# A change to a kernel

A Trainium2 kernel in raw Bass. Each change is traced through the code before it is run; then its result is given, and at the end why.

## The inputs

From the reference program:

~~~python
kernel_name = 'mk_adaln_d1_jaxref_r8_02bd31'
~~~

The reference program's inputs, by name, type and shape:

~~~text
L0_attn_x: float32 [8, 512, 128]
L0_attn_Wq: float32 [128, 128]
L0_attn_Wk: float32 [128, 128]
L0_attn_Wv: float32 [128, 256]
L0_attn_Wg: float32 [128, 256]
L0_attn_gk_w1: float32 [128, 16]
L0_attn_gk_w2: float32 [16, 128]
L0_attn_gk_b: float32 [128]
L0_attn_Wo: float32 [256, 128]
L0_attn_rms_w: float32 [64]
L0_ffn_router_w: float32 [8, 128]
L0_ffn_w1: float32 [8, 512, 128]
L0_ffn_w2: float32 [8, 128, 512]
L0_c: float32 [8, 128]
L0_wmod: float32 [128, 768]
~~~

## The kernel

This version passes the check below. Parts that the changes do not touch are left out, as marked.

~~~python
from contextlib import ExitStack
import numpy as np
import concourse.bass as bass
from concourse import mybir
F32 = mybir.dt.float32
F32R = mybir.dt.float32r
I32, U32 = mybir.dt.int32, mybir.dt.uint32
ALU = mybir.AluOpType
ACT = mybir.ActivationFunctionType
AX = mybir.AxisListType
P = 128
B, T, D = 8, 512, 128
H, HK, HV = 4, 32, 64
DK, DV = H * HK, H * HV
LR = 16
C = T // P
SUB = 32
NS = P // SUB
E, HID = 8, 512
KH = HID // P
HB = 2
KB = KH // HB
# ... lines 23 to 25 left out
N = B * T
TOP = 2
BT = 256
BH = BT // P
REG = N + BT
SPARE = E * REG
# ... lines 32 to 42 stand in the diff
RW = D + 2
def build_program(nc, x, cT, wmod, wq, wk, wvg, gk_w1, gk_w2, gk_b, wo, rms_w, rwT, w1T, w2T, out):
    rows_dram = nc.dram_tensor("expert_rows", (ROWS, RW), F32, kind="Internal").ap()
    y_dram = nc.dram_tensor("expert_out", (TOP * N, D), F32, kind="Internal").ap()
    with ExitStack() as ctx:
        def sb(name, shape, dt=F32):
            return ctx.enter_context(nc.sbuf_tensor(name, shape, dt))
# ... lines 50 to 55 left out
        Id = sb("Id", [P, P])
        X = sb("X", [P, B, C, D])
        GBr = sb("GBr", [P, B, D])
        Count = sb("Count", [P, C + 1, E])
        PadP = sb("PadP", [P, 1])
        PadRow = sb("PadRow", [P, BH, RW])
# ... lines 62 to 73 stand in the diff
        Stage = sa("Stage", [P, 1, HID])
        Wmod = sa("Wmod", [P, MODS * D])
        CT = sa("CT", [P, B])
        Wq, Wk = sa("Wq", [P, DK]), sa("Wk", [P, DK])
# ... lines 78 to 90 left out
        Place = sa("Place", [P, B, TOP, C], I32)
# ... lines 92 to 97 left out
        Rows = [sa(f"Rows{u}", [P, 4, D]) for u in range(2)]
        St6 = sa("St6", [P, 2, C, 6])
        Pad = sa("Pad", [P, 1])
        MV = sa("MV", [P, 2, C, 2])
# ... lines 102 to 108 stand in the diff
        Cum = sa("Cum", [P, C, NS, SUB])
        ExpQ = sa("ExpQ", [P, 2, T])
        ExpB = sa("ExpB", [P, T])
        Decay = sa("Decay", [P, C])
        KT = sa("KT", [P, C, NS, P])
        KE = sa("KE", [P, C, P])
        QE = sa("QE", [P, T])
        WoR = QE[:, 0:2 * D].rearrange("p (j d) -> p j d", j=2)
        QB = sa("QB", [P, H, T])
        QS = sa("QS", [P, T])
        VG = sa("VG", [P, C, DV])
        Sg = [sa(f"Sg{u}", [P, C, DV]) for u in range(2)]
        KEt = sa("KEt", [P, 3, P])
        PT = [sa(f"PT{i}", [P, H, P]) for i in range(2)]
        S = [sa(f"S{c}", [P, DV]) for c in range(3)]
# ... lines 124 to 126 left out
        Ms = sa("Ms", [P, 2, C * H])
        OT = sa("OT", [P, 2, T])
        Sq = OT[:].rearrange("p j t -> p (j t)").rearrange("p (c v) -> p c v", c=C)
        At = Stmp[:].rearrange("p a v -> p (a v)").rearrange("p (c d) -> p c d", c=C)
# ... lines 131 to 137 stand in the diff
        Pick = sa("Pick", [P, 2, TOP, C, E])
        Slot = sa("Slot", [P, TOP, C])
        SlotI = [sa(f"SlotI{u}", [P, TOP, C], U32) for u in range(2)]
        R1 = sa("R1", [P, 4, C])
        Nb = sa("Nb", [P, 4, E])
        NbI = sa("NbI", [P, 2, E], I32)
        Le = Stage[:].rearrange("p a n -> p (a n)")[:, 0:2 * LATE * E].rearrange("p (a j e) -> p a j e", a=2, e=E)
        Bl = sa("Bl", [P, 4, LATE])
        NbE = sa("NbE", [P, 6, E])
        LeE = Stage[:].rearrange("p a n -> p (a n)")[:, 0:2 * EB * E].rearrange("p (a j e) -> p a j e", a=2, e=E)
        BlE = sa("BlE", [P, 4, EB])
        a_ctx.close()
# ... lines 150 to 166 stand in the diff
            if isinstance(value, int) and value <= 0:
                return
            eng.wait_ge(s[name], value)
        block = ctx.enter_context(nc.Block())
        def last(b):
            return isinstance(b, int) and b == B - 1
        def output_gate(eng, ops, b, u):
            wait(eng, "o_sb", 2 * b + 2)
            wait(eng, "sq", b + 1)
            wait(eng, "vg", C * b + C)
# ... lines 177 to 188 left out
        def pipeline(eng, order, drain, blocks, **piece):
            steps = [(word[:-2], int(word[-2:])) for word in order.split()]
            assert sorted(n for n, k in steps) == sorted(piece)
            ahead, behind = max(k for n, k in steps), -min(k for n, k in steps)
            def turn(t, parity):
# ... lines 194 to 206 left out
            done = [word.split(":") for word in drain.split() if ":" in word]
            assert sorted(rest) == sorted((name, int(b)) for name, b in done)
            for word in drain.split():
                if ":" in word:
                    name, b = word.split(":")
                    piece[name](int(b), int(b) % 2)
                else:
                    blocks(word)
# ... lines 215 to 223 stand in the diff
                    a(0, 0, 0)
                    a(1, 1, 0)
                    b(0, 0, 0)
# ... lines 227 to 245 stand in the diff
            eng.wait_ge(s[scaled], n + 1)
            ops.tensor_tensor(X[:, b, :, :], Y[:, b, 0, :, :], X[:, b, :, :], ALU.add).then_inc(s[done], 1)
        @block.sync
        def _(sp):
            xv = x.rearrange("b (c p) d -> p b c d", p=P)
            sp.dma_start(CT[:], cT).then_inc(s["c_in"], 16)
            sp.dma_start(X[:, 0, :, :], xv[:, 0, :, :]).then_inc(s["xin0"], 16)
            sp.dma_start(Wmod[:], wmod).then_inc(s["wmod_in"], 16)
            for dst, src in ((Wq, wq), (Wk, wk), (Wvg, wvg), (W1k, gk_w1), (W2k, gk_w2), (Gb, gk_b)):
                sp.dma_start(dst[:], src).then_inc(s["proj_in"], 16)
# ... lines 256 to 283 left out
            for e in range(E):
                at = sp.value_load(PadAt[0:1, e:e + 1], min_val=e * REG, max_val=e * REG + N)
                sp.dma_start(rows_dram[bass.ds(at, BT), :].rearrange("(j p) d -> p j d", p=P), pad).then_inc(s["pads"], 16)
            sp.wait_ge(s["pads"], 16 * (E + 1))
            for u in range(2):
                sp.wait_ge(s[f"scat{u}"], 16 * TOP * C * B // 2)
            sp.wait_ge(s["tab_row"], 2)
            with sp.Fori(0, LATE // RING) as i:
                for r in range(RING):
# ... lines 293 to 304 stand in the diff
                    sp.wait_ge(s["yfin_p"], POOL_OUT.index(b) + 1)
                else:
                    sp.wait_ge(s["yfin"], DVE_OUT.index(b) + 1)
                sp.dma_start(ov[:, b, :, :], X[:, b, :, :]).then_inc(s["out_dma"], 16)
            sp.wait_ge(s["out_dma"], 16 * B)
        @block.gpsimd
        def _(pool):
            nc.gpsimd.memset(Id[:], 0.0).then_inc(s["ident_a"], 1)
# ... lines 313 to 316 left out
            nc.gpsimd.memset(EpsC[:], EPS).then_inc(s["const"], 1)
            nc.gpsimd.memset(Ones[:], 1.0).then_inc(s["const"], 1)
            pool.wait_ge(s["ident_a"], 5)
            nc.gpsimd.affine_select(out=Id[:], in_=Id[:], compare_op=ALU.not_equal, fill=1.0, base=0,
                                    pattern=[[-1, P]], channel_multiplier=1).then_inc(s["ident"], 1)
            nc.gpsimd.affine_select(out=Causal[:], in_=Causal[:], compare_op=ALU.is_ge, fill=0.0, base=0,
                                    pattern=[[1, P]], channel_multiplier=-1).then_inc(s["const"], 1)
            nc.gpsimd.affine_select(out=Earlier[:], in_=Earlier[:], compare_op=ALU.is_gt, fill=0.0, base=0,
                                    pattern=[[1, P]], channel_multiplier=-1).then_inc(s["const"], 1)
# ... lines 326 to 332 stand in the diff
                           allow_small_or_imprecise_dtypes=True).then_inc(s["const"], 1)
            nc.gpsimd.memset(KT[:], 0.0).then_inc(s["const"], 1)
            nc.gpsimd.memset(Count[:], 0.0).then_inc(s["const"], 1)
            nc.gpsimd.memset(PadRow[:], 0.0).then_inc(s["padrow"], 1)
            pool.wait_ge(s["padrow"], 1)
            nc.gpsimd.iota(PadRow[:, :, D:D + 1].bitcast(I32), pattern=[[P, BH], [0, 1]], base=TOP * N,
                           channel_multiplier=1).then_inc(s["padrow"], 1)
# ... lines 340 to 343 left out
                nc.gpsimd.tensor_tensor(PadP[:], Id[:, 0:1], Id[:, 0:1], ALU.mult).then_inc(s["held"], 1)
# ... lines 345 to 354 left out
            def low_parts(b, u):
                wait(pool, "w_hi", b + 1)
                nc.gpsimd.tensor_tensor(W1[:, b, 1, :], Stage[:, 0, :], W1[:, b, 0, :].bitcast(F32), ALU.subtract).then_inc(s["w_lo"], 1)
# ... lines 358 to 360 left out
            def project(b, u):
                if not last(b):
                    add_attention(pool, nc.gpsimd, b)
            def rows(b, u):
# ... lines 365 to 371 stand in the diff
                wait(pool, "w01", b + 1)
                carry_wait()
                for k in range(TOP):
                    for c in range(C):
                        nc.gpsimd.indirect_dma_start(
# ... lines 377 to 384 stand in the diff
                        y_dram, bass.IndirectOffsetOnAxis(ap=Ids[r][:, half, 0:1], axis=0), YS[r][:, half, :], None,
# ... lines 386 to 394 stand in the diff
            pool.wait_ge(s["gb_row"], B)
            for n, b in enumerate(POOL_OUT):
                result(pool, nc.gpsimd, b, n, ("ysum_p", "ygb_p", "yfin_p"))
        @block.scalar
        def _(act):
            nc.scalar.preload_act_table_set("natural_log_exp_and_others")
            act.wait_ge(s["c_in"], 16)
            nc.scalar.activation(SC[:, 0, :], CT[:], ACT.Abs).then_inc(s["silu_act"], 1)
            act.wait_ge(s["silu_act"], 1)
# ... lines 404 to 420 left out
            def transpose(b, u):
                wait(act, "cols", 2)
                wait(act, "xT1", b + 1)
                nc.scalar.activation(HT[:], psT[:], ACT.Identity, scale=Cols[:, 1, bass.ds(b, 1)],
                                     bias=Cols[:, 0, bass.ds(b, 1)]).then_inc(s["hT"], 1)
# ... lines 426 to 497 left out
            def gb_rows(b, u):
                wait(act, "rows_fin", b + 1)
                nc.scalar.copy(GBr[:, b, :], Rows[u][:, 3, :]).then_inc(s["gb_row"], 1)
            def rms(b, u):
                wait(act, "ms", b + 1)
                nc.scalar.activation(Ms[:, 1, :], Ms[:, 0, :], ACT.Ln, scale=1.0 / HV, bias=EpsC[:]).then_inc(s["lnms"], 1)
                wait(act, "lnms", b + 1)
# ... lines 505 to 514 stand in the diff
            def b(j, r, turn):
                for n in range(HB):
                    k = slice(n * KB, (n + 1) * KB)
# ... lines 518 to 533 stand in the diff
                "p2_keysT+0 p1_norm+1 p2_rows+0 p2_weights+0 p1_transpose+1 "
                "p2_output01+0 p1_rank+1 p1_query+1 p3_norm-1 p1_gates+1 p1_keycopy+1 p1_loggates+1 "
                "p2_output23+0 p2_squares+0 p1_values01+1 p3_logits-1 p2_gbrow+0 p1_values23+1 p2_rms+0 "
# ... lines 537 to 544 stand in the diff
                     p1_starts=decays_start, p1_keys=keys,
                     p2_keysT=scores, p2_rows=modulation, p2_weights=state, p2_output01=part(output, 0),
                     p2_output23=part(output, 1), p2_squares=squares, p2_gbrow=gb_rows, p2_rms=rms,
                     p2_transpose0=part(output_transpose, 0), p2_transpose1=part(output_transpose, 1),
                     p3_norm=norm2, p3_logits=logits, p3_rank=rank)
            run_blocks(act, step)
        @block.vector
        def _(dve):
            v = nc.vector
            dve.wait_ge(s["silu_act"], 3)
            v.scalar_tensor_tensor(SC[:, 3, :], CT[:], 0.0, SC[:, 2, :], ALU.min, ALU.subtract).then_inc(s["silu_dve"], 1)
            dve.wait_ge(s["silu_act"], 4)
            v.tensor_tensor(SilC[:], CT[:], SC[:, 3, :], ALU.mult).then_inc(s["silu_dve"], 1)
# ... lines 558 to 657 left out
                v.tensor_scalar(sg, gates, 0.0, 2.0, ALU.is_ge, ALU.mult).then_inc(s["rows_ab"], 1)
                v.tensor_scalar(ab, gates, -1.0, None, ALU.mult).then_inc(s["rows_ab"], 1)
# ... lines 660 to 684 left out
            def rows(b, u):
                wait(dve, f"scat{u}", (b - u) * (16 * TOP * C // 2))
                v.tensor_copy(HR[u][:, :, :, D:D + 1].rearrange("p k c o -> p k (c o)").bitcast(I32), Place[:, b, :, :]).then_inc(s["row_id"], 1)
            def logits(b, u):
                wait(dve, "h2", 2 * b + 2)
                for k in range(TOP):
                    v.tensor_copy(HR[u][:, k, :, 0:D], H2[:]).then_inc(s["row_h"], 1)
            def logits_copy(b, u):
                wait(dve, "lg_ps", b + 1)
# ... lines 694 to 699 stand in the diff
                v.tensor_tensor(Rk[:, 1, :, :, :], other, mine, ALU.is_equal).then_inc(s["rk01"], 1)
                v.tensor_reduce(R1[:, 0, :], LG[:], axis=AX.X, op=ALU.max).then_inc(s["route"], 1)
                wait(dve, "rk01", 2 * b + 2)
# ... lines 703 to 714 stand in the diff
                rank = Sm[:, 2, :, :]
                v.tensor_scalar(Sel[:], rank, TOP - 0.5, None, ALU.is_lt).then_inc(s["sel"], 1)
                for k in range(TOP):
                    v.tensor_scalar(Sel2[:, k, :, :], rank, float(k), None, ALU.is_equal).then_inc(s["sel2"], 1)
            def counts(b, u):
# ... lines 720 to 724 left out
                for c in range(C):
                    wait(dve, "count", b * C + c)
                    v.tensor_tensor(Count[:, c + 1, :], Count[:, c, :], Sel[:, c, :], ALU.add).then_inc(s["count"], 1)
# ... lines 728 to 746 stand in the diff
            def slots(b, u):
                flat = lambda a: a.rearrange("p c e -> p (c e)").rearrange("p (o n) -> p o n", o=1).to_broadcast([P, TOP, C * E])
                sel2 = Sel2[:].rearrange("p k c e -> p k (c e)")
# ... lines 750 to 762 stand in the diff
                    v.tensor_copy(NbE[:, 0, :], psT[:, CNT:CNT + E]).then_inc(s["cnt_sb"], 1)
                    wait(dve, "cnt_sb", 1)
            chain = [0]
            def link(ins):
                chain[0] += 1
                ins.then_inc(s["table"], 1)
                dve.wait_ge(s["table"], chain[0])
            def early_table():
# ... lines 771 to 776 left out
                over = lambda a: a.rearrange("p (o e) -> p o e", o=1).to_broadcast([P, EB, E])
                jn = Jn[:, 0:EB].rearrange("p (j o) -> p j o", o=1).to_broadcast([P, EB, E])
                link(v.tensor_tensor(LeE[:, 0, :, :], over(ends), jn, ALU.is_le))
                link(v.tensor_reduce(BlE[:, 0, :], LeE[:, 0, :, :], axis=AX.X, op=ALU.add))
                v.tensor_copy(Tab[:, 1, 0:EB], BlE[:, 0, :]).then_inc(s["tab_e"], 1)
                link(v.tensor_tensor(LeE[:, 1, :, :], LeE[:, 0, :, :], over(f), ALU.mult))
                link(v.tensor_reduce(BlE[:, 1, :], LeE[:, 1, :, :], axis=AX.X, op=ALU.add))
                link(v.tensor_tensor(BlE[:, 2, :], Jn[:, 0:EB], BlE[:, 1, :], ALU.subtract))
# ... lines 785 to 791 stand in the diff
                link(v.tensor_scalar(before, before, float(EB), None, ALU.min))
                link(v.tensor_tensor(took, took, before, ALU.subtract))
                dve.wait_ge(s["cnt_ps"], 1)
                link(v.tensor_copy(Nb[:, 0, :], psT[:, CNT:CNT + E]))
                v.tensor_tensor(PadAt[:], Nb[:, 0, :], RegE[:], ALU.add).then_inc(s["pad_at"], 1)
                link(v.tensor_scalar(NbI[:, 0, :], Nb[:, 0, :], float(BT - 1), None, ALU.add))
                link(v.tensor_scalar(NbI[:, 1, :], NbI[:, 0, :], BT.bit_length() - 1, None, ALU.logical_shift_right))
                link(v.tensor_copy(Nb[:, 1, :], NbI[:, 1, :]))
                link(v.tensor_copy(ahead, Nb[:, 1, :]))
# ... lines 801 to 815 stand in the diff
                dve.wait_ge(s["tab_e"], 2)
            def a(j, r, turn):
                wait(dve, "h_ps", j * HB - HB)
                at = dve.value_load(Tab[0:1, 1, j:j + 1] if isinstance(j, int) else Tab[0:1, 1, bass.ds(j, 1)],
                                    min_val=0, max_val=E - 1)
# ... lines 821 to 841 stand in the diff
                "p1_stats+1 p2_mask0+0 p1_norm+1 p2_mask1+0 p2_state+0 p3_stats-1 p2_rows+0 p2_rowgates+0 "
# ... lines 843 to 852 stand in the diff
                     p2_mask1=part(masked, 1), p2_state=state, p2_rows=output, p2_rowgates=row_gates,
                     p2_mask2=part(masked, 2), p2_mask3=part(masked, 3),
                     p2_squares=rms, p2_rms=rms_norm, p2_project=project, p3_stats=stats2, p3_norm=norm2,
                     p3_places=rows, p3_rows=logits, p3_logits=logits_copy, p3_rank=rank, p3_counts=counts,
                     p3_softmax=softmax, p3_slots=slots)
            run_blocks(dve, step)
            dve.wait_ge(s["gb_row"], B)
# ... lines 860 to 862 left out
        def _(pe):
            mm = nc.tensor.matmul
            pe.wait_ge(s["wmod_in"], 16)
            pe.wait_ge(s["silu_dve"], 2)
            for j in range(2):
                ins = mm(psT[:, j * B:(j + 1) * B], Wmod[:, j * D:(j + 1) * D], SilC[:], start=True, stop=True)
# ... lines 869 to 871 left out
            def transpose(b, u):
                wait(pe, "xhat1", C * b + C)
                wait(pe, "rows", b)
                for c in range(C):
                    ins = nc.tensor.transpose(psT[:, c * P:(c + 1) * P], Xh[:, c, :], Id[:])
                ins.then_inc(s["xT1"], 1)
# ... lines 878 to 909 left out
            def chunk(b, u, c):
# ... lines 911 to 920 left out
                for h in range(H):
                    ins = mm(o[:, h * HV:(h + 1) * HV], PT[c % 2][:, h, :], VG[:, c, h * HV:(h + 1) * HV],
                             start=(c == 0), stop=(c == 0 or h == H - 1), skip_group_check=True)
                ins.then_inc(s["o_ps"], 1)
            def scores(b, u):
                wait(pe, "ktil", (NS + 1) * b + NS + 1)
                wait(pe, "s_tmp", 2 * b)
                for c in range(3):
                    ins = nc.tensor.transpose(psK[:, c * P:(c + 1) * P], KE[:, c, :], Id[:])
                ins.then_inc(s["ket_ps"], 1)
            def modulation(b, u):
                wait(pe, "silu_b", b + 1)
                wait(pe, "slot", b - 1)
                if isinstance(b, int) and b == EARLY + 1:
                    wait(pe, "cnt_sb", 1)
                mm(psT[:], SilB[:], Wmod[:, 2 * D:6 * D], start=True, stop=True).then_inc(s["rows_ps"], 1)
            def state(b, u):
                wait(pe, "ket", b + 1)
                wait(pe, "vg", C * b + C)
                for c in range(3):
                    ds = psD[:, c * DV:(c + 1) * DV] if c < 2 else psK[:, 0:DV]
                    ins = mm(ds, KEt[:, c, :], VG[:, c, 0:DV], start=True, stop=True)
# ... lines 943 to 952 stand in the diff
            def project(b, u):
                wait(pe, "wo_fin", 1)
                wait(pe, "oT", 2 * b + 2)
                wait(pe, "o_sb", 2 * b + 2)
                for c in range(C):
                    for j in range(2):
                        ins = mm(psO[:, c * P:(c + 1) * P], OT[:, j, c * P:(c + 1) * P], Wo[:, j, :],
                                 start=(j == 0), stop=(j == 1))
                ins.then_inc(s["at_ps"], 1)
            def logits(b, u):
# ... lines 963 to 966 left out
                for c in range(C):
                    ins = nc.tensor.transpose(psT[:, c * P:(c + 1) * P], H2[:, c, :], Id[:])
                ins.then_inc(s["xT2"], 1)
            def logits_mm(b, u):
                wait(pe, "h2T", b + 1)
                wait(pe, "attn_in", 64)
                for c in range(C):
                    ins = mm(psT[:, c * E:(c + 1) * E], H2T[:, c * P:(c + 1) * P], Rw[:], start=True, stop=True)
                ins.then_inc(s["lg_ps"], 1)
            def rank(b, u):
                wait(pe, "lg", b + 1)
                wait(pe, "count", b * C + C)
                if isinstance(b, int) and b in (EARLY - 1, B - 1):
                    mm(psT[:, CNT:CNT + E], Ones[:], Count[:, C, :], start=True, stop=True).then_inc(s["cnt_e" if b < B - 1 else "cnt_ps"], 1)
                pos = psT[:, 2 * C * E:3 * C * E]
                mm(pos, Earlier[:], Sel[:].rearrange("p c e -> p (c e)"), start=True, stop=False)
                mm(pos, Ones[:], Count[:, 0:C, :].rearrange("p c e -> p (c e)"), start=False, stop=True).then_inc(s["pos_ps"], 1)
            def expert(j):
# ... lines 985 to 1003 stand in the diff
                        ins = mm(o, w1[1], XThi[r % 2][:], start=False, stop=True)
# ... lines 1005 to 1017 stand in the diff
                if word == "fill":
                    pe.wait_ge(s["tab_e"], 1)
                    pe.wait_ge(s["w_lo"], E)
                    pe.wait_ge(s["w2_in"], 16)
# ... lines 1022 to 1035 stand in the diff
                     p2_rows=modulation, p2_state=state, p2_chunk0=part(chunk, 0), p2_chunk1=part(chunk, 1),
                     p2_score2=part(score, 2), p2_score3=part(score, 3), p2_chunk2=part(chunk, 2),
# ... lines 1038 to 1043 stand in the diff
    import concourse.bacc as bacc
    from concourse.bass_utils import run_bass_kernel_spmd
    i = {k.removeprefix("L0_"): np.asarray(v) for k, v in inputs.items()}
    laid = {
# ... lines 1048 to 1072 left out
~~~

## The check

Each version is built for the chip and then run in the instruction-level simulator with its race detector on. The run must end, and the outputs must be finite and agree with the reference within bounds. A version can fail by a data race, a semaphore race, a deadlock, NaN or inf, wrong values, a read of memory that it has not written, or a refusal by the build. The simulator fills memory that was never written with NaN and refuses most reads of bytes that still belong to an earlier tile.

## Change 1, to the kernel above

~~~diff
--- before.py
+++ after.py
@@ -32,11 +32,12 @@
 ROWS = SPARE + BT
 RING = 4
 NBLK = (TOP * N + E * (BT - 1)) // BT
+TURN = 8
 EARLY = B - 2
 EB = 16
 LATE = NBLK - EB
-assert EB % RING == 0 and EB * BT <= TOP * T * EARLY - E * (BT - 1) + BT - 1
-TURNS = (LATE - 2) // RING
+assert EB % TURN == 0 and EB * BT <= TOP * T * EARLY - E * (BT - 1) + BT - 1
+TURNS = (LATE - 2) // TURN
 POOL_OUT = (1, 5)
 DVE_OUT = tuple(b for b in range(B) if b not in POOL_OUT)
 START = 1
@@ -62,12 +63,12 @@
         Tab = sb("Tab", [P, 2, NBLK], I32)
         PadAt = sb("PadAt", [P, E], I32)
         XR = [sb(f"XR{r}", [P, BH, RW]) for r in range(RING)]
-        Ids = [sb(f"Ids{r}", [P, BH, 2], U32) for r in range(RING)]
+        Ids = [sb(f"Ids{r}", [P, BH, 2], U32) for r in range(TURN)]
         W1b = [sb(f"W1b{u}", [P, 2, HID], F32R) for u in range(2)]
         XThi = [sb(f"XThi{u}", [P, BT], F32R) for u in range(2)]
         XTlo = [sb(f"XTlo{u}", [P, BT], F32R) for u in range(2)]
         G = [sb(f"G{u}", [P, KH, BT]) for u in range(2)]
-        YS = [sb(f"YS{r}", [P, BH, D]) for r in range(RING)]
+        YS = [sb(f"YS{r}", [P, BH, D]) for r in range(TURN)]
         a_ctx = ExitStack()
         def sa(name, shape, dt=F32):
             return a_ctx.enter_context(nc.sbuf_tensor(name, shape, dt))
@@ -102,7 +103,7 @@
         LnV, Rstd = sa("LnV", [P, 2, C]), sa("Rstd", [P, 2, C])
         Xh = sa("Xh", [P, C, D])
         HT = sa("HT", [P, T])
-        H2T = sa("H2T", [P, T])
+        H2T = Xh[:].rearrange("p c d -> p (c d)")
         Q, K = sa("Q", [P, T]), sa("K", [P, C, P])
         GL, Ln1 = sa("GL", [P, T]), sa("Ln1", [P, T])
         UT = Ln1[0:LR, :]
@@ -131,7 +132,7 @@
         H2 = sa("H2", [P, C, D])
         HR = [sa(f"HR{u}", [P, TOP, C, RW]) for u in range(2)]
         LG = sa("LG", [P, C, E])
-        Rk = sa("Rk", [P, 2, C, E, E])
+        Rk = Xh[:].rearrange("p c d -> p (c d)").rearrange("p (a c e j) -> p a c e j", a=2, c=C, e=E)
         Sm = sa("Sm", [P, 4, C, E])
         Sel = sa("Sel", [P, C, E])
         Sel2 = sa("Sel2", [P, TOP, C, E])
@@ -150,17 +151,23 @@
         Y = sb("Y", [P, B, TOP, C, D])
         psA = [bank(f"ps{i}") for i in range(8)]
         psT, pjA, pjB, psS0, psS1, psK, psD, psO = psA
-        psX, psY = psS1[:, 0:BT], psS0[:, 0:BT]
-        psH = ((pjA, pjB), (psK, psD))
         CNT = 3 * C * E
+        def is_early(j):
+            return isinstance(j, int) and j < EB
+        def bank_x(j, r):
+            return ((psK, psS1) if is_early(j) else (psK, psT))[r % 2]
+        def bank_h(j, r):
+            return (pjA, pjB) if is_early(j) or r % 2 == 0 else (psS0, psS1)
+        def bank_y(j, r):
+            return psD if is_early(j) or r % 2 == 0 else psO
         names = ("c_in wmod_in proj_in attn_in ident_a ident const silu_b cols_ps cols rows_ps rows rows_used rows_mul "
                  "rows_fin wo_fin bn1 mv1 lnv1 rstd1 xhat1 xT1 hT uT_ps uT q_ps q_sb gl_ps gl_sb k_ps k_sb vg_ps abs1 "
                  "ex1 ln1 g16 cum difk difq expk expq expb ktil qe hmask qblk qs ket_ps "
                  "ket sc_ps pt ds_ps s_tmp s_st o_ps o_sb sq ms lnms rms onrm ogat at_ps at_g x2 bn2 mv2 lnv2 rstd2 "
                  "xhat2 h2 xT2 h2T lg_ps lg row_h row_id rk4 sh ex sel sel2 carry count pos_ps slot w01 slotu scat0 scat1 "
                  "stage w2_in w_hi w_lo cnt_ps tab_row tab_e pad_at padrow pads table gb_row decay xt_ps xt_hi xt_lo h_ps "
-                 "gelu w1_b y_ps ys0 ys1 ysum ygb yfin ysum_p ygb_p yfin_p out_dma silu_act silu_dve rk01 rows_ab oT_ps held "
-                 "cnt_e cnt_sb xin0 xin1 route ids xblk0 xblk1 xblk2 xblk3 ysc0 ysc1 ysc2 ysc3 xin2 vg oT ").split()
+                 "gelu w1_b y_ps ysum ygb yfin ysum_p ygb_p yfin_p out_dma silu_act silu_dve rk01 rows_ab oT_ps held "
+                 "cnt_e cnt_sb xin0 xin1 route place2 ys ids xblk0 xblk1 xblk2 xblk3 ysc0 ysc1 ysc2 ysc3 ysc4 ysc5 ysc6 ysc7 xin2 vg oT ").split()
         names += [f"y_in{b}" for b in range(B)]
         s = {n: sem(n) for n in names}
         def wait(eng, name, value):
@@ -215,9 +222,9 @@
         def block_pipeline(a, b, c):
             def step(j, r, turn, rest):
                 if rest >= 2:
-                    a(j + 2, (r + 2) % RING, turn + (r + 2) // RING)
+                    a(j + 2, (r + 2) % TURN, turn + (r + 2) // TURN)
                 if rest >= 1:
-                    b(j + 1, (r + 1) % RING, turn + (r + 1) // RING)
+                    b(j + 1, (r + 1) % TURN, turn + (r + 1) // TURN)
                 c(j, r, turn)
             def early(word):
                 if word == "fill":
@@ -227,19 +234,19 @@
                     return
                 first, _, end = word.partition("-")
                 for j in range(int(first), int(end or first) + 1):
-                    step(j, j % RING, j // RING, 2)
+                    step(j, j % TURN, j // TURN, 2)
             return step, early
         def run_blocks(eng, step):
             with eng.Fori(0, TURNS) as i:
-                for r in range(RING):
-                    step(i * RING + (EB + r), r, i + EB // RING, 2)
-            for j in range(EB + TURNS * RING, NBLK):
-                step(j, j % RING, j // RING, NBLK - 1 - j)
+                for r in range(TURN):
+                    step(i * TURN + (EB + r), r, i + EB // TURN, 2)
+            for j in range(EB + TURNS * TURN, NBLK):
+                step(j, j % TURN, j // TURN, NBLK - 1 - j)
         def nothing(j, r, turn):
             pass
         def result(eng, ops, b, n, names):
             added, scaled, done = names
-            eng.wait_ge(s[f"y_in{b}"], 16 * TOP)
+            eng.wait_ge(s[f"y_in{b}"], 16)
             ops.tensor_tensor(Y[:, b, 0, :, :], Y[:, b, 0, :, :], Y[:, b, 1, :, :], ALU.add).then_inc(s[added], 1)
             eng.wait_ge(s[added], n + 1)
             ops.tensor_tensor(Y[:, b, 0, :, :], Y[:, b, 0, :, :], GBr[:, b:b + 1, :].to_broadcast([P, C, D]), ALU.mult).then_inc(s[scaled], 1)
@@ -293,12 +300,11 @@
                     next_load(i * RING + (EB + r), r)
             for j in range(EB + LATE // RING * RING, NBLK):
                 next_load(j, j % RING)
-            for r in range(RING):
-                sp.wait_ge(s[f"ysc{r}"], 16 * BH * len(range(r, NBLK, RING)))
-            yv = y_dram.rearrange("(k b c p) d -> p b k c d", p=P, c=C, b=B)
+            for r in range(TURN):
+                sp.wait_ge(s[f"ysc{r}"], 16 * BH * len(range(r, NBLK, TURN)))
+            yv = y_dram.rearrange("(b p n) d -> p b (n d)", p=P, b=B)
             for b in range(B):
-                for k in range(TOP):
-                    sp.dma_start(Y[:, b, k, :, :], yv[:, b, k, :, :]).then_inc(s[f"y_in{b}"], 16)
+                sp.dma_start(Y[:, b, :, :, :].rearrange("p k c d -> p (k c d)"), yv[:, b, :]).then_inc(s[f"y_in{b}"], 16)
             ov = out.rearrange("b (c p) d -> p b c d", p=P)
             for b in range(B):
                 if b in POOL_OUT:
@@ -326,7 +332,7 @@
             nc.gpsimd.memset(Restart[:, :, 0:1], 0.0).then_inc(s["const"], 1)
             nc.gpsimd.affine_select(out=Before[:], in_=Before[:], compare_op=ALU.is_gt, fill=0.0, base=0,
                                     pattern=[[1, E], [-1, E]], channel_multiplier=0).then_inc(s["const"], 1)
-            nc.gpsimd.iota(Place[:], pattern=[[T, B], [N, TOP], [P, C]], base=0, channel_multiplier=1).then_inc(s["const"], 1)
+            nc.gpsimd.iota(Place[:], pattern=[[P * TOP * C, B], [C, TOP], [1, C]], base=0, channel_multiplier=TOP * C).then_inc(s["const"], 1)
             nc.gpsimd.iota(RegE[:], pattern=[[REG, E]], base=0, channel_multiplier=0,
                            allow_small_or_imprecise_dtypes=True).then_inc(s["const"], 1)
             nc.gpsimd.iota(Jn[:], pattern=[[1, NBLK]], base=0, channel_multiplier=0,
@@ -365,7 +371,7 @@
                 if not last(b):
                     modulate(pool, nc.gpsimd, b, u)
             def scatter(b, u):
-                wait(pool, "held", b + 6 if last(b) else b)
+                wait(pool, "held", b + 7 if last(b) else b + 6 if isinstance(b, int) and b == EARLY else b)
                 wait(pool, "slotu", b + 1)
                 wait(pool, "row_h", TOP * b + TOP)
                 wait(pool, "row_id", b + 1)
@@ -377,8 +383,8 @@
                             rows_dram, bass.IndirectOffsetOnAxis(ap=SlotI[u][:, k, c:c + 1], axis=0), HR[u][:, k, c, :], None,
                             bounds_check=ROWS - 1, oob_is_err=False).then_inc(s[f"scat{u}"], 16)
             def c(j, r, turn):
-                wait(pool, "held", j + B if not isinstance(j, int) or j >= 6 else j + B - 1)
-                wait(pool, f"ys{r % 2}", turn * (BH * RING // 2) + (r // 2 + 1) * BH)
+                wait(pool, "held", j + B if not isinstance(j, int) or j >= 7 else j + B - 1 if j == 6 else j + B - 2)
+                wait(pool, "ys", j * BH + BH)
                 carry_wait()
                 for half in range(BH):
                     nc.gpsimd.indirect_dma_start(
@@ -386,9 +392,9 @@
                         bounds_check=TOP * N - 1, oob_is_err=False).then_inc(s[f"ysc{r}"], 16)
             step, early = block_pipeline(nothing, nothing, c)
             pipeline(pool, (
-                "p1_keys+1 p1_starts+1 p2_project+0 p3_scatter-1 p3_rows+0 p2_weights+1 "
+                "p1_keys+1 p1_starts+1 p2_project+0 p3_scatter-1 p2_weights+1 p3_rows+0 "
                 "p2_outgate+1"),
-                     "p2_project:7 p3_scatter:6 p3_rows:7 0-5 p3_scatter:7 6-15", early,
+                     "p2_project:7 0-5 p3_scatter:6 p3_rows:7 6 p3_scatter:7 7-15", early,
                      p1_keys=keys, p1_starts=queries_start, p2_weights=low_parts, p2_outgate=gate_output,
                      p2_project=project, p3_rows=rows, p3_scatter=scatter)
             run_blocks(pool, step)
@@ -505,10 +511,10 @@
                 nc.scalar.activation(Ms[:, 1, :], Ms[:, 1, :], ACT.Exp, scale=-0.5).then_inc(s["rms"], 1)
             def output_transpose(b, u, j):
                 wait(act, "oT_ps", 2 * b + j + 1)
-                nc.scalar.copy(OT[:, j, :], ((psT, psO) if last(b) else (psS0, psS1))[j][:]).then_inc(s["oT"], 1)
+                nc.scalar.copy(OT[:, j, :], ((psS0, psO) if last(b) else (psS0, psS1))[j][:]).then_inc(s["oT"], 1)
             def logits(b, u):
                 wait(act, "xT2", b + 1)
-                nc.scalar.copy(H2T[:], psT[:]).then_inc(s["h2T"], 1)
+                nc.scalar.copy(H2T, psT[:]).then_inc(s["h2T"], 1)
             def rank(b, u):
                 wait(act, "sh", b + 1)
                 nc.scalar.activation(Sm[:, 1, :, :], Sm[:, 0, :, :], ACT.Exp).then_inc(s["ex"], 1)
@@ -518,16 +524,29 @@
                     wait(act, "h_ps", j * HB + (n + 1))
                     if n == 0:
                         wait(act, "y_ps", j - 1)
-                    nc.scalar.activation(G[r % 2][:, k, :], psH[r % 2][n][:].rearrange("p (k t) -> p k t", k=KB),
+                    nc.scalar.activation(G[r % 2][:, k, :], bank_h(j, r)[n][:].rearrange("p (k t) -> p k t", k=KB),
                                          ACT.Gelu).then_inc(s["gelu"], 1)
             def a(j, r, turn):
                 wait(act, "xt_ps", j + 1)
                 wait(act, "h_ps", j * HB - HB)
-                nc.scalar.copy(XThi[r % 2][:], psX).then_inc(s["xt_hi"], 1)
-            step, early_blocks = block_pipeline(a, b, nothing)
+                nc.scalar.copy(XThi[r % 2][:], bank_x(j, r)[:, 0:BT]).then_inc(s["xt_hi"], 1)
+            def c(j, r, turn):
+                wait(act, "y_ps", j + 1)
+                wait(act, f"ysc{r}", turn * (16 * BH))
+                wait(act, "ids", j + 1)
+                y = bank_y(j, r)[:, 0:BT].rearrange("p (h d) -> p h d", h=BH)
+                for half in range(BH):
+                    nc.scalar.activation(YS[r][:, half, :], y[:, half, :], ACT.Copy,
+                                         scale=Ids[r][:, half, 1:2].bitcast(F32)).then_inc(s["ys"], 1)
+            step, early_blocks = block_pipeline(a, b, c)
             def early(word):
                 if word in ("exp", "gelu"):
                     nc.scalar.preload_act_table_set({"exp": "natural_log_exp_and_others", "gelu": "gelu_and_others"}[word])
+                elif word == "fill_a":
+                    a(0, 0, 0)
+                    a(1, 1, 0)
+                elif word == "fill_b":
+                    b(0, 0, 0)
                 else:
                     early_blocks(word)
             pipeline(act, (
@@ -537,8 +556,8 @@
                 "p1_differences+1 p1_decays+1 p2_transpose0+0 p2_transpose1+0 p1_starts+1 p3_rank-1 "
                 "p1_keys+1"),
                      "p2_keysT:7 p2_rows:7 p2_weights:7 p2_output01:7 p3_norm:6 p2_output23:7 p2_squares:7 p3_logits:6 "
-                     "p2_gbrow:7 p2_rms:7 p3_rank:6 gelu fill 0 p2_transpose0:7 p2_transpose1:7 1 2 exp p3_norm:7 gelu 3 "
-                     "p3_logits:7 4 5 exp p3_rank:7 gelu 6-15", early,
+                     "fill_a p2_rms:7 gelu fill_b 0 p2_gbrow:7 1 p2_transpose0:7 p2_transpose1:7 2 3 exp p3_rank:6 p3_norm:7 "
+                     "gelu 4 5 p3_logits:7 6 7 exp p3_rank:7 gelu 8-15", early,
                      p1_norm=norm1, p1_transpose=transpose, p1_rank=query, p1_query=query_copy, p1_gates=gates,
                      p1_keycopy=keys_copy, p1_loggates=log_gates, p1_values01=part(values, range(0, 2)),
                      p1_values23=part(values, range(2, 4)), p1_differences=differences, p1_decays=decays,
@@ -694,6 +713,7 @@
                 v.tensor_copy(LG[:], psT[:, 0:C * E].rearrange("p (c e) -> p c e", c=C)).then_inc(s["lg"], 1)
             def rank(b, u):
                 wait(dve, "lg", b + 1)
+                wait(dve, "xT1", b + 3 if not isinstance(b, int) or b < B - 3 else B)
                 mine = LG[:].rearrange("p c (e o) -> p c e o", o=1).to_broadcast([P, C, E, E])
                 other = LG[:].rearrange("p c (o e) -> p c o e", o=1).to_broadcast([P, C, E, E])
                 v.tensor_tensor(Rk[:, 0, :, :, :], other, mine, ALU.is_gt).then_inc(s["rk01"], 1)
@@ -703,12 +723,12 @@
                 bf = Before[:].rearrange("p e j -> p (e j)").rearrange("p (o n) -> p o n", o=1).to_broadcast([P, C, E * E])
                 rk = [Rk[:, j, :, :, :].rearrange("p c e j -> p c (e j)") for j in range(2)]
                 v.tensor_tensor(rk[1], rk[1], bf, ALU.mult).then_inc(s["route"], 1)
-                wait(dve, "route", 9 * b + 1)
+                wait(dve, "route", 7 * b + 1)
                 v.tensor_tensor(Sm[:, 0, :, :], LG[:], R1[:, 0, :].rearrange("p (c o) -> p c o", o=1).to_broadcast([P, C, E]),
                                 ALU.subtract).then_inc(s["sh"], 1)
-                wait(dve, "route", 9 * b + 2)
+                wait(dve, "route", 7 * b + 2)
                 v.tensor_tensor(rk[0], rk[0], rk[1], ALU.add).then_inc(s["route"], 1)
-                wait(dve, "route", 9 * b + 3)
+                wait(dve, "route", 7 * b + 3)
                 v.tensor_reduce(Sm[:, 2, :, :].rearrange("p c e -> p (c e)"), Rk[:, 0, :, :, :].rearrange("p c e j -> p (c e) j"),
                                 axis=AX.X, op=ALU.add).then_inc(s["rk4"], 1)
                 wait(dve, "rk4", b + 1)
@@ -728,19 +748,19 @@
             def softmax(b, u):
                 wait(dve, "ex", b + 1)
                 v.tensor_reduce(R1[:, 1, :], Sm[:, 1, :, :], axis=AX.X, op=ALU.add).then_inc(s["route"], 1)
-                wait(dve, "route", 9 * b + 4)
+                wait(dve, "route", 7 * b + 4)
                 v.reciprocal(R1[:, 2, :], R1[:, 1, :]).then_inc(s["route"], 1)
-                wait(dve, "route", 9 * b + 5)
+                wait(dve, "route", 7 * b + 5)
                 v.tensor_tensor(Sm[:, 3, :, :], Sm[:, 1, :, :], R1[:, 2, :].rearrange("p (c o) -> p c o", o=1).to_broadcast([P, C, E]),
                                 ALU.mult).then_inc(s["route"], 1)
-                wait(dve, "route", 9 * b + 6)
+                wait(dve, "route", 7 * b + 6)
                 wait(dve, "sel2", b * TOP + TOP)
                 flat = lambda a: a.rearrange("p c e -> p (c e)").rearrange("p (o n) -> p o n", o=1).to_broadcast([P, TOP, C * E])
                 sel2 = Sel2[:].rearrange("p k c e -> p k (c e)")
                 pick = [Pick[:, j, :, :, :].rearrange("p k c e -> p k (c e)") for j in range(2)]
                 pickr = [Pick[:, j, :, :, :].rearrange("p k c e -> p (k c) e") for j in range(2)]
                 v.tensor_tensor(pick[0], sel2, flat(Sm[:, 3, :, :]), ALU.mult).then_inc(s["route"], 1)
-                wait(dve, "route", 9 * b + 7)
+                wait(dve, "route", 7 * b + 7)
                 wait(dve, f"scat{u}", (b - u) * (16 * TOP * C // 2))
                 v.tensor_reduce(HR[u][:, :, :, D + 1:D + 2].rearrange("p k c o -> p (k c) o"),
                                 Pick[:, 0, :, :, :].rearrange("p k c e -> p (k c) e"), axis=AX.X, op=ALU.add).then_inc(s["w01"], 1)
@@ -750,13 +770,13 @@
                 pick = [Pick[:, j, :, :, :].rearrange("p k c e -> p k (c e)") for j in range(2)]
                 pickr = [Pick[:, j, :, :, :].rearrange("p k c e -> p (k c) e") for j in range(2)]
                 wait(dve, "pos_ps", b + 1)
-                v.tensor_tensor(Sm[:, 0, :, :], psT[:, 2 * C * E:3 * C * E].rearrange("p (c e) -> p c e", c=C),
+                v.tensor_tensor(Sm[:, 2, :, :], psT[:, 2 * C * E:3 * C * E].rearrange("p (c e) -> p c e", c=C),
                                 RegE[:].rearrange("p (o e) -> p o e", o=1).to_broadcast([P, C, E]), ALU.add).then_inc(s["slot"], 1)
                 wait(dve, "slot", b + 1)
-                v.tensor_tensor(pick[1], sel2, flat(Sm[:, 0, :, :]), ALU.mult).then_inc(s["route"], 1)
-                wait(dve, "route", 9 * b + 8)
-                v.tensor_reduce(Slot[:].rearrange("p k c -> p (k c)"), pickr[1], axis=AX.X, op=ALU.add).then_inc(s["route"], 1)
-                wait(dve, "route", 9 * b + 9)
+                v.tensor_tensor(pick[1], sel2, flat(Sm[:, 2, :, :]), ALU.mult).then_inc(s["place2"], 1)
+                wait(dve, "place2", 2 * b + 1)
+                v.tensor_reduce(Slot[:].rearrange("p k c -> p (k c)"), pickr[1], axis=AX.X, op=ALU.add).then_inc(s["place2"], 1)
+                wait(dve, "place2", 2 * b + 2)
                 v.tensor_copy(SlotI[u][:], Slot[:]).then_inc(s["slotu"], 1)
                 if isinstance(b, int) and b == EARLY - 1:
                     wait(dve, "cnt_e", 1)
@@ -785,7 +805,7 @@
                 link(v.tensor_scalar(BlE[:, 3, :], BlE[:, 0, :], float(REG), None, ALU.mult))
                 v.scalar_tensor_tensor(Tab[:, 0, 0:EB], BlE[:, 2, :], float(BT), BlE[:, 3, :], ALU.mult, ALU.add).then_inc(s["tab_row"], 1)
                 dve.wait_ge(s["tab_e"], 1)
-            def late_table():
+            def late_counts():
                 took, before, ahead = NbE[:, 3, :], NbE[:, 4, :], NbE[:, 5, :]
                 link(v.tensor_scalar(took, NbE[:, 2, :], float(EB), None, ALU.min))
                 link(v.tensor_tensor(before, NbE[:, 2, :], NbE[:, 1, :], ALU.subtract))
@@ -801,15 +821,18 @@
                 link(v.tensor_tensor(ahead[:, 0:E - 1], Nb[:, 1, 0:E - 1], took[:, 1:E], ALU.subtract))
                 link(v.tensor_tensor(Nb[:, 2, :], Nb[:, 1, :], took, ALU.subtract))
                 link(v.tensor_tensor_scan(Nb[:, 3, :], Ones[:, 0:E], Nb[:, 2, :], 0.0, ALU.mult, ALU.add))
-                over = lambda a: a.rearrange("p (o e) -> p o e", o=1).to_broadcast([P, LATE, E])
+            def over_late(a):
+                return a.rearrange("p (o e) -> p o e", o=1).to_broadcast([P, LATE, E])
+            def late_experts():
                 jn = Jn[:, 0:LATE].rearrange("p (j o) -> p j o", o=1).to_broadcast([P, LATE, E])
-                link(v.tensor_tensor(Le[:, 0, :, :], over(Nb[:, 3, :]), jn, ALU.is_le))
+                link(v.tensor_tensor(Le[:, 0, :, :], over_late(Nb[:, 3, :]), jn, ALU.is_le))
                 link(v.tensor_reduce(Bl[:, 0, :], Le[:, 0, :, :], axis=AX.X, op=ALU.add))
                 v.tensor_scalar(Tab[:, 1, EB:], Bl[:, 0, :], float(E - 1), None, ALU.min).then_inc(s["tab_e"], 1)
-                link(v.tensor_tensor(Le[:, 1, :, :], Le[:, 0, :, :], over(ahead), ALU.mult))
+                link(v.tensor_tensor(Le[:, 1, :, :], Le[:, 0, :, :], over_late(NbE[:, 5, :]), ALU.mult))
                 link(v.tensor_reduce(Bl[:, 1, :], Le[:, 1, :, :], axis=AX.X, op=ALU.add))
+            def late_rows():
                 link(v.tensor_tensor(Bl[:, 2, :], Jn[:, 0:LATE], Bl[:, 1, :], ALU.subtract))
-                link(v.tensor_scalar(Bl[:, 2, :], Bl[:, 2, :], took[:, 0:1], float(BT), ALU.add, ALU.mult))
+                link(v.tensor_scalar(Bl[:, 2, :], Bl[:, 2, :], NbE[:, 3, 0:1], float(BT), ALU.add, ALU.mult))
                 link(v.tensor_scalar(Bl[:, 3, :], Bl[:, 0, :], float(REG), None, ALU.mult))
                 link(v.tensor_tensor(Bl[:, 1, :], Bl[:, 2, :], Bl[:, 3, :], ALU.add))
                 v.tensor_scalar(Tab[:, 0, EB:], Bl[:, 1, :], float(SPARE), None, ALU.min).then_inc(s["tab_row"], 1)
@@ -821,21 +844,19 @@
                 v.tensor_copy(W1b[r % 2][:], W1[:, bass.ds(at, 1), :, :].rearrange("p o a n -> p (o a) n")).then_inc(s["w1_b"], 1)
                 wait(dve, "xt_ps", j + 1)
                 wait(dve, f"ysc{r}", turn * (16 * BH))
-                v.tensor_copy(Ids[r][:], XR[r][:, :, D:RW].bitcast(U32)).then_inc(s["ids"], 1)
+                v.tensor_copy(Ids[r][:], XR[r % RING][:, :, D:RW].bitcast(U32)).then_inc(s["ids"], 1)
                 wait(dve, "xt_hi", j + 1)
-                v.tensor_tensor(XTlo[r % 2][:], psX, XThi[r % 2][:].bitcast(F32), ALU.subtract).then_inc(s["xt_lo"], 1)
-            def c(j, r, turn):
-                wait(dve, "y_ps", j + 1)
-                y = psY.rearrange("p (h d) -> p h d", h=BH)
-                for half in range(BH):
-                    v.tensor_scalar(YS[r][:, half, :], y[:, half, :], Ids[r][:, half, 1:2].bitcast(F32), None,
-                                    ALU.mult).then_inc(s[f"ys{r % 2}"], 1)
-            step, early_blocks = block_pipeline(a, nothing, c)
+                v.tensor_tensor(XTlo[r % 2][:], bank_x(j, r)[:, 0:BT], XThi[r % 2][:].bitcast(F32), ALU.subtract).then_inc(s["xt_lo"], 1)
+            step, early_blocks = block_pipeline(a, nothing, nothing)
             def early(word):
                 if word == "table":
                     early_table()
                 elif word == "table2":
-                    late_table()
+                    late_counts()
+                elif word == "table3":
+                    late_experts()
+                elif word == "table4":
+                    late_rows()
                 else:
                     early_blocks(word)
             pipeline(dve, (
@@ -843,10 +864,10 @@
                 "p3_norm-1 p2_mask2+0 p3_places-1 p2_mask3+0 p1_loggates+1 p1_sums+1 p3_rows-1 "
                 "p1_differences+1 p2_squares+0 p1_diffq+1 p2_rms+0 p3_logits-1 p1_keys01+1 p1_keys23+1 "
                 "p3_rank-1 p1_keysend+1 p3_counts-1 p2_project+0 p3_softmax-1 p3_slots-1 p2_silu+1"),
-                     "p2_mask0:7 p2_mask1:7 p2_state:7 p3_stats:6 p2_rows:7 p2_rowgates:7 p3_norm:6 p2_mask2:7 p3_places:6 "
-                     "p2_mask3:7 table p3_rows:6 p2_squares:7 p3_logits:6 p3_rank:6 p3_counts:6 fill p2_rms:7 p3_softmax:6 "
-                     "p3_slots:6 0 1 p2_project:7 p3_stats:7 2 p3_norm:7 3 p3_places:7 p3_rows:7 4 p3_logits:7 p3_rank:7 "
-                     "p3_counts:7 5 p3_softmax:7 p3_slots:7 table2 6-15", early,
+                     "p2_mask0:7 p2_mask1:7 table p2_state:7 p2_mask2:7 p3_stats:6 p2_mask3:7 p3_norm:6 p2_rows:7 p2_rowgates:7 "
+                     "p3_places:6 p3_rows:6 fill p2_squares:7 0 p2_rms:7 1 p3_logits:6 p3_rank:6 2 p3_counts:6 p2_project:7 3 "
+                     "p3_stats:7 p3_slots:6 4 p3_norm:7 5 p3_places:7 p3_rows:7 p3_softmax:6 6 p3_logits:7 p3_rank:7 7 p3_counts:7 8 "
+                     "9 p3_slots:7 p3_softmax:7 10 table2 11 table3 12 table4 13-15", early,
                      p1_stats=stats1, p1_norm=norm1, p1_loggates=values, p1_sums=sums, p1_differences=differences,
                      p1_diffq=differences_q, p1_keys01=part(keys, range(0, 2)), p1_keys23=part(keys, range(2, 4)),
                      p1_keysend=keys_end, p2_silu=scores, p2_mask0=part(masked, 0),
@@ -943,10 +964,8 @@
                 ins.then_inc(s["ds_ps"], 1)
             def output_transpose(b, u):
                 wait(pe, "onrm", b + 1)
-                if last(b):
-                    wait(pe, "slot", b)
                 wait(pe, "pt", C * b + C)
-                for j, ps in enumerate((psT, psO) if last(b) else (psS0, psS1)):
+                for j, ps in enumerate((psS0, psO) if last(b) else (psS0, psS1)):
                     for c in range(C):
                         ins = nc.tensor.transpose(ps[:, c * P:(c + 1) * P], O[:, c, j * P:(j + 1) * P], Id[:])
                     ins.then_inc(s["oT_ps"], 1)
@@ -985,19 +1004,22 @@
                 at = Tab[0:1, 1, j:j + 1] if isinstance(j, int) else Tab[0:1, 1, bass.ds(j, 1)]
                 return pe.value_load(at, min_val=0, max_val=E - 1)
             def a(j, r, turn):
-                wait(pe, f"xblk{r}", turn * 16 + 16)
-                wait(pe, "xt_lo", j)
+                wait(pe, f"xblk{r % RING}", turn * (16 * TURN // RING) + 16 * (r // RING + 1))
+                wait(pe, "xt_lo", j - 1)
                 for half in range(BH):
-                    ins = nc.tensor.transpose(psX[:, half * P:(half + 1) * P], XR[r][:, half, 0:D], Id[:])
+                    ins = nc.tensor.transpose(bank_x(j, r)[:, half * P:(half + 1) * P], XR[r % RING][:, half, 0:D], Id[:])
                 ins.then_inc(s["xt_ps"], 1)
             def b(j, r, turn):
                 wait(pe, "xt_lo", j + 1)
                 wait(pe, "w1_b", j + 1)
-                wait(pe, "gelu", (j - 1) * HB)
+                if not is_early(j):
+                    wait(pe, "gelu", j * HB if isinstance(j, int) and j < EB + 2 else (j - 1) * HB)
                 for n in range(HB):
+                    if is_early(j):
+                        wait(pe, "gelu", (j - 1) * HB + n + 1)
                     for i in range(KB):
                         k = n * KB + i
-                        o = psH[r % 2][n][:, i * BT:(i + 1) * BT]
+                        o = bank_h(j, r)[n][:, i * BT:(i + 1) * BT]
                         w1 = [W1b[r % 2][:, part, k * P:(k + 1) * P] for part in range(2)]
                         mm(o, w1[0], XThi[r % 2][:], start=True, stop=False)
                         mm(o, w1[0], XTlo[r % 2][:], start=False, stop=False)
@@ -1005,13 +1027,13 @@
                     ins.then_inc(s["h_ps"], 1)
             def c(j, r, turn):
                 e = expert(j)
-                wait(pe, f"ys{(r + 1) % 2}", turn * (BH * RING // 2) + (r + 1) // 2 * BH)
+                wait(pe, "ys", j * BH if is_early(j) or isinstance(j, int) and j < EB + 2 else j * BH - BH)
                 wait(pe, "gelu", j * HB + HB)
                 for half in range(BH):
                     t = slice(half * P, (half + 1) * P)
                     for k in range(KH):
                         w2 = W2[:, bass.ds(e, 1), k, :].rearrange("p o d -> p (o d)")
-                        ins = mm(psY[:, half * D:(half + 1) * D], G[r % 2][:, k, t], w2, start=(k == 0), stop=(k == KH - 1))
+                        ins = mm(bank_y(j, r)[:, half * D:(half + 1) * D], G[r % 2][:, k, t], w2, start=(k == 0), stop=(k == KH - 1))
                 ins.then_inc(s["y_ps"], 1)
             step, early_blocks = block_pipeline(a, b, c)
             def early(word):
@@ -1022,14 +1044,15 @@
                     pe.wait_ge(s["pt"], C * B)
                     pe.wait_ge(s["vg"], C * B)
                     pe.wait_ge(s["s_st"], 3 * B)
+                    pe.wait_ge(s["s_tmp"], 2 * B)
                 early_blocks(word)
             pipeline(pe, (
                 "p1_transpose+1 p2_chunk1+0 p1_rank+1 p1_query+1 p1_gates+1 p1_keys+1 p2_score2+0 "
                 "p2_score3+0 p2_chunk2+0 p2_chunk3+0 p3_transpose-1 p1_values0+1 p1_values1+1 "
                 "p1_values2+1 p1_values3+1 p3_logits-1 p2_transpose+0 p2_project+0 p2_keysT+1 p3_rank-1 "
                 "p2_score0+1 p2_score1+1 p2_rows+1 p2_state+1 p2_chunk0+1"),
-                     "p2_chunk1:7 p2_score2:7 p2_score3:7 p2_chunk2:7 p2_chunk3:7 p3_transpose:6 p3_logits:6 p3_rank:6 "
-                     "fill 0 p2_transpose:7 1 p2_project:7 2 3 p3_transpose:7 4 p3_logits:7 5 p3_rank:7 6-15", early,
+                     "p2_chunk1:7 p2_score2:7 p2_score3:7 p2_chunk2:7 p2_chunk3:7 p3_transpose:6 fill p3_logits:6 0 1 p2_transpose:7 2 "
+                     "p2_project:7 3 p3_rank:6 4 5 p3_transpose:7 6 p3_logits:7 7 8 p3_rank:7 9-15", early,
                      p1_transpose=transpose, p1_rank=query, p1_query=query_q, p1_gates=gates, p1_keys=gates_k,
                      p1_values0=part(values, 0), p1_values1=part(values, 1), p1_values2=part(values, 2),
                      p1_values3=part(values, 3), p2_keysT=scores, p2_score0=part(score, 0), p2_score1=part(score, 1),
@@ -1038,6 +1061,8 @@
                      p2_chunk3=part(chunk, 3), p2_transpose=output_transpose, p2_project=project,
                      p3_transpose=logits, p3_logits=logits_mm, p3_rank=rank)
             pe.wait_ge(s["tab_e"], 2)
+            pe.wait_ge(s["at_g"], B)
+            pe.wait_ge(s["oT"], 2 * B)
             run_blocks(pe, step)
 _INS = ["x", "cT", "wmod", "wq", "wk", "wvg", "gk_w1", "gk_w2", "gk_b", "wo", "rms_w", "rwT", "w1T", "w2T"]
 def kernel(**inputs):
~~~

### Trace

1. The diff in order.
 - TURN=8 is added; the assert and TURNS use it.
 - Ids and YS grow from 4 to 8 copies.
 - H2T and Rk become views of Xh.
 - Bank choice becomes bank_x / bank_h / bank_y; semaphores ys0/ys1 go, and ys, place2, ysc4..7 arrive.
 - block_pipeline and run_blocks step by 8; y_in waits 16.
 - SP: final ysc waits over 8; one y load per b.
 - Pool: Place iota; held counts; ys wait; drain order.
 - ACT: last output transpose uses psS0; new c evacuates y into YS; fill is split; drain order.
 - DVE: xT1 wait in rank; route 9→7 per block; slots uses Sm[2] and place2; c removed; late table cut in three; drain order.
 - PE: slot wait removed; waits in a, b, c; s_tmp, at_g, oT waits; drain order.

2. Constants. NBLK=(8192+8·255)//256=39 and LATE=23, so TURNS=(23-2)//8=2. The Fori runs j=16..31 and the tail 32..38. EB%8=0, and 4096 ≤ 6144-2040+255=4359 holds. Space: +4·1024+4·16, −2·2048, a net 64 bytes per partition.

3. Do Place and the y view agree? The row is 1024b+8p+4k+c. The view "(b p n) d" has n=8, and Y's (k c d) gives n=4k+c. They agree, and one DMA per b gives 16.

4. Does Xh survive its three uses? In turn t, DVE norm1 writes Xh for t+1, and PE transposes it before p3_transpose of t-1. ACT's H2T copy waits xT2, which is later on PE, where matmuls complete in order. rank waits "lg", so the H2T reads are over, and it waits xT1 ≥ b+3=t+2. Rk's last read is closed by `wait(dve, "rk4", b + 1)` before the next norm1. H2T of block 7 needs h2 of 7, which DVE issues after rank:6. Closed.

5. Does route still count right? rank adds 3 (max, mult, add) and softmax adds 4 (sum, reciprocal, mult, pick0), so 7. softmax:6 precedes rank:7 in the drain. slots:6 now precedes softmax:6, so its sum moves from Sm[0] (ACT may still read it) to Sm[2]. Sel2 reaches slots through count, PE's pos_ps and DVE's strict FIFO; the head of counts is left out. No fault appears.

6. Held counts. Pool's drain is c0-5, scatter:6, c6, scatter:7, c7-15. Prior increments for c0 are 6 = j+B-2; scatter:6 has 12=b+6; c6 has 13=j+B-1; scatter:7 has 14=b+7; c7 has 15=j+B. All match.

7. Could the drains wait in a ring?
 - PE fill needs xt_lo 1, hence DVE fill, hence ACT fill_a, which follows ACT logits:6 and PE p3_transpose:6, issued before fill.
 - ACT fill_b follows rms:7, which needs DVE p2_squares:7, right after DVE fill.
 - PE p2_transpose:7 follows step 1 and needs DVE p2_rms:7, before DVE 1.
 - PE rank:6 precedes step 4; DVE slots:6 follows its step 3.
 - DVE a(15), in step 13, needs ysc7 of block 7, hence scatter:7 and softmax:7, before DVE 10.

 No ring is found.

8. ysc. Two scatters of 16 per block; block j=8·turn+r waits turn·32, which is block j-8 complete. The end waits 32·len(range(r,39,8)). xblk: turn·32+16(r//4+1)=16(j//4+1). Right.

9. Operands of ACT c. PSUM source, SBUF output and a [P,1] scale pointer, which the Trainium skill's ScalarE pages allow as a per-partition SBUF operand in fp32. Ids are guarded by `wait(act, "ids", j + 1)`. Copy is among the filler functions of every table set, so the gelu set holds it.

10. bank_x at the hand-over. Early: even psK, odd psS1; late: odd psT. a(17), called from early step 15, writes psT after xt_lo 16. DVE produces that for a(15) in step 13, after table2 has copied CNT. Closed. First uses: fill waits s_st, s_tmp and pt, which free psK, psD and psS1.

11. bank_h at the hand-over. b(16) is called from early step 15 with the int 16 and waits gelu 32, so pjA/pjB of block 15 are free. b(17), in the Fori, uses psS0/psS1; it waits xt_lo 18, and oT 2B was waited before. Closed.

12. bank_y at the hand-over. Early blocks all use psD; late even blocks psD, late odd psO. The wait is
`wait(pe, "ys", j * BH if is_early(j) or isinstance(j, int) and j < EB + 2 else j * BH - BH)`.
Which form does c(16) get? step(j) calls a(j+2), b(j+1), c(j), so early calls c only for 0..15. c(16) is called from `step(i * TURN + (EB + r), r, ...)`, where j is a loop expression and not an int. It therefore waits ys 16·2-2=30, which shows blocks 0..14 evacuated. Block 15's y lies in psD, and r=0 sends block 16 to psD too.

13. Does another wait order ACT's read of block 15 before PE's c(16)? ACT step 15 is a(17), b(16), c(15). PE c(16) waits gelu 16·2+2=34, from ACT b(16), which stands ahead of c(15) in ACT's FIFO. PE b(17) waits xt_lo 18 (from xt_hi 18, ACT a(17), also ahead of c(15)), w1_b 18 and gelu 32. PE a(18) waits xt_lo 17 and its xblk load. The waits before run_blocks are tab_e 2, at_g and oT, none fed by c(15). DVE a(17) waits ysc1 at 64, block 9 at the latest. Only ys 31 and 32 show c(15) done, and PE asks for 32 first in c(17). So the activation reads of psD for block 15 and the matmul writes of psD for block 16 have no order between them. PE runs b(17)'s matmuls in between, but that is only timing.

14. Does it recur? c(17) goes to psO, freed by the at_g wait. c(18) waits ys 34, covering block 16 in psD. From there alternation holds, so the gap is at block 16 alone.

15. Weighing. Deadlock, addressing and table checks close on the printed lines. The one open place is the psD hand-over: the int-only guard never applies to c(16). Same bank, same partitions, PE write against ACT read, unordered on every schedule. The Trainium skill's PSUM page makes two engines on one bank and quadrant a collision. The forecast is that the race detector reports it, as a data race on psD.

Verdict before the run: it fails with a data race (chance of passing: 8 in 100).

### Result

The version failed with a data race.

~~~text
PsumBankConflict: PSUM bank conflict (core 0): PE WRITE(ps6) and the earlier Activation READ(ps6) both use PSUM bank 6, partitions 0-31, and nothing orders them: the earlier instruction is Activation instruction #450 and engine PE is only synchronized with Activation instructions through #448.
Prior Instruction I-2337 : ACT Activation out=[dt.float32@YS7_set+128:[[256, 128], [1, 128]]] in=[dt.float32@ps6_set+128:[[512, 128], [1, 128]], 0, dt.float32@Ids7_set+3:[[4, 128], [1, 1]], 0] func=ActivationFunctionType.Copy  update:S[ys]++1
Current Instruction I-6702 :  PE Matmult out=[dt.float32@ps6_set:[[512, 128], [1, 128]]] in=[dt.float32@W2_set:R[PE_tmp_6700][[4096, 128], [1, 128]], dt.float32@G0_set:[[1024, 128], [1, 128]]] start_tensor_calc=True stop_tensor_calc=False tile_size=(128, 128) tile_position=(0, 0) 
~~~

## Trying a fix

Steps 12 and 13 found it: ps6 is psD, Activation #450 is block 15's second half (YS7, Ids7), PE stops at #448, and G0 marks `c(16)`. The repair must require ys 32 before the loop, since `c(16)` carries a loop expression.

~~~diff
--- before.py
+++ after.py
@@ -1063,4 +1063,5 @@
             pe.wait_ge(s["tab_e"], 2)
             pe.wait_ge(s["at_g"], B)
+            pe.wait_ge(s["ys"], EB * BH)
             pe.wait_ge(s["oT"], 2 * B)
             run_blocks(pe, step)
~~~

The new wait orders both psD reads of block 15 before block 16's matmuls. It cannot close a ring: PE's early step 15 has already issued a(17), b(16) and c(15), which ACT needs, and block 7's scatters precede on Pool. Later ys increments need y_ps 17, after this wait. b(17) uses psS0 and psS1, and c(17) uses psO, so both stay covered. The remaining risk is a later fault that this one hid. Chance of passing: 88 in 100.

The patched version passed the check.

The run confirms that the added wait orders block 15's reads before `c(16)`; nothing was run on a chip. It also holds back a(18) and b(17), giving up their overlap with ACT's c(15). "must require ys 32 before the loop" is too strong: `j * BH` in every `c` would do, at the price of the alternation's overlap. "G0 marks `c(16)`" is too strong: every even block writes psD from G0. It is the earlier read, block 15's, with PE synchronized only through #448, that leaves `c(16)`, because `c(18)` and later even blocks first wait for ys 34 or more.

## Why change 1 failed

The rule is that two engines' accesses to one PSUM bank and quadrant need an order between them; it comes from the message and the Trainium skill's PSUM page. Before the change, `c` waited `turn * (BH * RING // 2) + (r + 1) // 2 * BH` on the other parity's count, which covered the previous block with a looped j as well. On a chip, that page reports PSUM_COLLISION and wrong read data where the accesses overlap (not run).

The trace in hindsight. The forecast of a data race was right, and steps 12 and 13 decided it.

Step 13's "Only ys 31 and 32 show c(15) done" is false: xt_lo 19 does too, through ACT's a(18), which follows c(15), and PE meets it in b(18), still after c(16).

Step 2's "a net 64 bytes per partition", a sum of tensor sizes, holds only while the `sa` buffers live: H2T and Rk were `sa`, freed by `a_ctx.close()`, so beside Y the sizes add up to 4160 bytes more. The passing build settles space.

Step 6 rested on left-out `carry_wait` lines, and step 5 partly on the head of `counts`. The patched version's pass settles both for the checker.

To carry over. When blocks move from unrolled calls to a hardware loop and the bank rotation changes there, check the first looped block's wait count against the last unrolled user of its bank, and check whether an `isinstance(j, int)` guard can be true at that call.
